# Softmax-attention layer, then linear-attention layer with a top-1 expert router

A Trainium2 kernel in raw Bass, and a series of changes to it. Each change is traced through the code, then its result is given.

The kernel chains stages over 8192 tokens: projections and softmax attention, a closing stage, linear attention, a second closing stage with a router, the experts and a combine. `stage_close` walks 16 chunks of 512 tokens; each engine runs its own `step(t, r)` in four unrolled steps, a `Fori` loop and a tail (with a router, gpsimd is fully unrolled instead), over buffers with rings of four or two slots. With a router and no gain, `LNS` is 1 and `LAG` is 3: the tensor engine writes logits in `route` and expert counts in `count`, and the vector engine reads them in `choose` and `assign`. `to`, `py`, `tp` and `ta` then take seven PSUM banks, and the 3·4·16 fp32 values of `pl`, 768 bytes per partition, lie in one bank of their own. Within a stage, order between engines and DMAs comes from hand-placed `then_inc` and `wait_ge` calls.

## The inputs

The reference program's inputs, by name, type and shape:

~~~text
L0_attn_x: float32 [4, 2048, 256]
L0_attn_W_qkv: float32 [256, 768]
L0_attn_b_qkv: float32 [768]
L0_attn_A_qkv: float32 [256, 8]
L0_attn_B_qkv: float32 [8, 768]
L0_attn_W_proj: float32 [256, 256]
L0_attn_b_proj: float32 [256]
L0_attn_A_proj: float32 [256, 8]
L0_attn_B_proj: float32 [8, 256]
L0_ffn_attn_mask: bool [1024, 1024]
L0_ffn_Wg: float32 [256, 16]
L0_ffn_Wq: float32 [16, 256, 64]
L0_ffn_bq: float32 [16, 64]
L0_ffn_Wkv: float32 [16, 256, 128]
L0_ffn_bkv: float32 [16, 128]
L0_ffn_Wo: float32 [16, 64, 256]
L0_ffn_bo: float32 [256]
L0_ffn_ln_g: float32 [256]
L0_ffn_ln_b: float32 [256]
L1_attn_Wqkv: float32 [768, 256]
L1_attn_bqkv: float32 [768]
L1_attn_Wout: float32 [256, 256]
L1_attn_bout: float32 [256]
L1_attn_proj: float32 [16, 16, 64]
L1_ffn_Wg: float32 [256, 16]
L1_ffn_bg: float32 [16]
L1_ffn_W1: float32 [16, 256, 1024]
L1_ffn_b1: float32 [16, 1024]
L1_ffn_W2: float32 [16, 1024, 256]
L1_ffn_b2: float32 [16, 256]
~~~

## The kernel

This version passes the check below. Parts that the changes do not touch are left out, as marked.

~~~python
from contextlib import ExitStack
import concourse.bass as bass
from concourse import mybir
F32 = mybir.dt.float32
BF16 = mybir.dt.bfloat16
I32 = mybir.dt.int32
ALU = mybir.AluOpType
ACT = mybir.ActivationFunctionType
AX = mybir.AxisListType.X
P = 128
B, N, C = 4, 2048, 256
TOK = B * N
H, D = 16, 16
CH = C // P
SUP = 512
TS = SUP // P
NS = TOK // SUP
HG = 4
NG = H // HG
HW = 32
KB = N // P
PARTS = 3
QROWS = (0, 0, 0, 1, 1, 2)
KROWS = (0, 1, 2, 0, 1, 0)
SR = 16 * len(QROWS)
SRM = SR + PARTS
NC = B * NG * (N // SUP)
CPG = N // SUP
LN_EPS = 1e-5
MF = 64
NE, FF = 16, 1024
CAP = -(-TOK // NE)
NT = TOK // P
FB = FF // P
class Core:
    def __init__(self, nc, tag):
        self.nc, self.tag, self.ctx = nc, tag, ExitStack()
        self.sems = []
    def __enter__(self):
        return self
    def __exit__(self, *error):
        self.ctx.close()
        if self.sems:
            self.nc.clear_and_free_semaphores(self.sems)
            self.nc.all_engine_barrier()
    def sb(self, name, shape, dt=F32):
        return self.ctx.enter_context(self.nc.sbuf_tensor(f"{self.tag}_{name}", list(shape), dt))
    def ps(self, name, shape, dt=F32):
        return self.ctx.enter_context(self.nc.psum_tensor(f"{self.tag}_{name}", list(shape), dt))
    def sem(self, name):
        self.sems.append(self.nc.alloc_semaphore(f"{self.tag}_{name}"))
        return self.sems[-1]
    def pool_dma_sem(self, name):
        return self.nc.alloc_semaphore(f"{self.tag}_{name}")
    def block(self):
        return self.ctx.enter_context(self.nc.Block())
def wait_alone(eng, semaphore, value):
    eng.wait_ge(semaphore, value)
    eng.nop(nofuse=True)
def identity(nc, pool, tile, ready):
    pool.memset(tile[:, :], 0.0).then_inc(ready, 1)
    pool.wait_ge(ready, 1)
    pool.affine_select(out=tile[:, :], in_=tile[:, :], compare_op=ALU.not_equal, fill=1.0, base=0,
                       pattern=[[-1, P]], channel_multiplier=1).then_inc(ready, 1)
def stage_qkv(nc, x, w, w_bias, a_t, b_up, q_parts, k_parts, v_rows):
    with Core(nc, "qkv") as m:
# ... lines 67 to 83 left out
        const_in = m.sem("const_in")
        x_in = [m.pool_dma_sem(f"x_in{par}") for par in range(2)]
        lora_made = m.sem("lora_made")
        w_merged = m.sem("w_merged")
# ... lines 88 to 102 left out
        def _(sp):
# ... lines 104 to 109 left out
            with sp.Fori(0, NS // 2) as i:
                for par in range(2):
                    t = 2 * i + par
                    for r in range(4):
                        dst = (q_parts if r < 2 else k_parts)[:, (r % 2) * P:(r % 2 + 1) * P, bass.ds(t * SUP, SUP)]
                        wait_alone(sp, low_made, 4 * t + r + 1)
                        sp.dma_start(dst.rearrange("s p n -> p s n"), part[:, r]).then_inc(qk_out[r], 16)
# ... lines 117 to 136 left out
        def _(pe):
# ... lines 138 to 153 left out
            def project(i, par, more=True):
                t = 2 * i + par
                pe.wait_ge(xt_read_a, t + 1)
                pe.wait_ge(xt_read_v, t + 1)
                for r in range(4):
                    pe.wait_ge(qk_read, 4 * t if r < 2 else 4 * t + r - 1)
                    for c in range(CH):
                        mm = pe.matmul(pq[:, r % 2], wm[:, c, r * P:(r + 1) * P], xt[:, par, c],
                                       start=(c == 0), stop=(c == CH - 1))
                    mm.then_inc(qk_made, 1)
                if more:
                    turn(t + 1, i + par, 1 - par)
                pe.wait_ge(v_read, 2 * t)
                for jj in range(2):
                    for j in (2 * jj, 2 * jj + 1):
                        for c in range(CH):
                            mm = pe.matmul(pv[:, jj, j % 2], xt[:, par, c, j * P:(j + 1) * P], wm[:, c, 2 * C:3 * C],
                                           start=(c == 0), stop=(c == CH - 1))
                    mm.then_inc(v_made, 1)
# ... lines 173 to 179 left out
        def _(act):
            with act.Fori(0, NS // 2) as i:
                for par in range(2):
# ... lines 183 to 185 left out
                    for r in range(4):
                        act.wait_ge(qk_made, 4 * t + r + 1)
                        act.wait_ge(low_made, (4 * t + r - 1) if r >= 2 else 4 * t)
                        act.wait_ge(qk_out[r], 16 * t)
                        act.activation(full[:, r % 2], pq[:, r % 2], ACT.Identity, bias=bias_col[:, r:r + 1])
# ... lines 191 to 203 left out
            def turned(t, par):
                dve.wait_ge(xt_made, CH * (t + 1))
                dve.tensor_copy(xt[:, par, 1], pt[:, 1]).then_inc(xt_read_v, 1)
# ... lines 207 to 229 left out
def stage_attention(nc, q_parts, k_parts, v_rows, m_rows, ctx_out):
    with Core(nc, "att") as m:
# ... lines 232 to 256 left out
        ctx_read = m.sem("ctx_read")
        ctx_stored = m.pool_dma_sem("ctx_stored")
        half_made = m.sem("half_made")
        half_read = m.sem("half_read")
# ... lines 261 to 266 left out
        turn_read = m.sem("turn_read")
        m_stored = m.pool_dma_sem("m_stored")
        m_in = m.pool_dma_sem("m_in")
        KEYS = 16 * len(KROWS)
        QUERIES = 16 * len(QROWS)
        NP = 4
        PN, PK = N // NP, KB // NP
        UN = KB * HG
        HN = 2 * HG * TS
# ... lines 276 to 279 left out
        def where(n):
            return n // (NG * CPG), (n // CPG) % NG, n % CPG
        @block.sync
        def _(sp):
            def keys(dst, G, lo, hi, sem):
                b, g = G // NG, G % NG
                for j, s in enumerate(KROWS):
                    src = k_parts[s, bass.ds(g * HG * D, HG * D), :][:, bass.ds(b * N + lo, hi - lo)]
                    sp.dma_start(dst(16 * j, lo, hi), src.rearrange("(h d) n -> d h n", d=D)).then_inc(sem, 16)
            def load_km(G):
                keys(lambda r, lo, hi: km[r:r + 16, bass.ds(G % 2, 1), :, :].rearrange("p a h n -> p (a h) n"), G, 0, N, km_in)
            def load_ke(G, p):
                keys(lambda r, lo, hi: ke[r:r + 16, :, lo:hi], G, p * PN, (p + 1) * PN, ke_in[p])
            def load_v(G, p):
                b, g = G // NG, G % NG
                src = v_rows[bass.ds(b * N + p * PN, PN), :][:, bass.ds(g * HG * HW, HG * HW)]
                sp.dma_start(vv[:, p * PK:(p + 1) * PK], src.rearrange("(k p) n -> p k n", p=P)).then_inc(v_in[p], 16)
            def load_qe(n):
                b, g, c = where(n)
                for j, s in enumerate(QROWS):
                    src = q_parts[s, bass.ds(g * HG * D, HG * D), :][:, bass.ds(b * N + c * SUP, SUP)]
                    dst = qe[16 * j:16 * j + 16, bass.ds(n % 4, 1), :, :].rearrange("p a h n -> p (a h) n")
                    sp.dma_start(dst, src.rearrange("(h d) n -> d h n", d=D)).then_inc(qe_in, 16)
            def load_qm(n, h):
                b, g, c = where(n)
                for j, s in enumerate(QROWS):
                    src = q_parts[s, bass.ds((g * HG + h) * D, D), :][:, bass.ds(b * N + c * SUP, SUP)]
                    sp.dma_start(qm[16 * j:16 * j + 16, h], src).then_inc(qm_in[h], 16)
# ... lines 308 to 362 left out
            def context(n):
                b, g, c = where(n)
                wait_alone(pool, ctx_read, n + 1)
                dst = ctx_out[bass.ds((b * NG + g) * P, P), bass.ds(c * SUP, SUP)]
                pool.dma_start(dst, ob[:, :]).then_inc(ctx_stored, 16)
# ... lines 368 to 375 left out
        AHEAD = 4
        LAST_PIECES = KB - AHEAD
        @block.tensor
        def _(pe):
# ... lines 380 to 395 left out
            def turn(n, through):
                pe.wait_ge(low_made, n + 1)
                wait_alone(pe, half_read, through)
                pe.transpose(sm[0:PARTS * 16, 0, 0, 0:P // 2].bitcast(BF16), ms[:, :, :].rearrange("p s j -> p (s j)"),
                             identb[:, :]).then_inc(turned, 1)
            def maxima(n, k, half, one=True, two=True):
# ... lines 402 to 406 left out
                if k == LAST_PIECES + 1 and half == 1 and one:
                    turn(n + 1, HN * (n + 2) + (3 if two else 0))
            def score(n, kb, h):
                i = kb * HG + h
# ... lines 411 to 458 left out
        def _(act):
            def context(n):
                act.wait_ge(pv_made, KB * (n + 1))
                if not (isinstance(n, int) and n == 0):
                    act.wait_ge(ctx_stored, 16 * n)
                act.activation(ob[:, :], oc[:, :], ACT.Copy).then_inc(ctx_read, 1)
            def chunk(n, first=False):
                for kb in range(KB):
                    if not (first and kb < 4):
                        act.wait_ge(pv_made, KB * n + kb - 3)
                    for h in range(HG):
                        i = kb * HG + h
                        act.wait_ge(score_made, UN * n + i + 1)
                        act.activation(pr[:, kb % 4, h], se[:, i % 3], ACT.Exp, scale=float(D) ** -0.5).then_inc(exp_made, 1)
                    if kb == 0 and not first:
                        context(n - 1)
# ... lines 475 to 480 left out
            def reduce(n, j):
                for half in range(2):
                    dve.wait_ge(half_made, HN * n + 2 * j + half + 1)
                    dve.reduce_max(mx[:, j, half:half + 1], sm[:, half].rearrange("p a n -> p (a n)"), AX).then_inc(half_read, 1)
# ... lines 485 to 521 left out
def stage_close(nc, tag, ctx_in, x, w, bias, x_out, xt_out, lora=None, gain=None, router=None, delta=0.0):
    with Core(nc, tag) as m:
        LNS = 3 if gain else 1
        RING = 4
        LAG = min(LNS + 2, RING)
# ... lines 527 to 546 left out
        OUT = 1 if router else 2
        to = m.ps("to", [P, OUT, SUP])
        py = m.ps("py", [P, 2, 2, C])
        if lora:
            at = m.sb("at", [8, C])
            bu = m.sb("bu", [8, C])
            wm = m.sb("wm", [P, CH, C])
        else:
            wm = w_in
        if gain:
# ... lines 557 to 560 left out
        if router:
            w_g, b_g, slots, gates, buf = router
            SKIP = 2 * TOK
            wg = m.sb("wg", [P, CH, NE])
# ... lines 565 to 568 left out
            before = m.sb("before", [P, P], BF16)
            lg = m.sb("lg", [P, 2, TS, NE])
            top = m.sb("top", [P, TS])
            ex = m.sb("ex", [P, TS, NE])
            cand = m.sb("cand", [P, TS, NE])
            low = m.sb("low", [P, 2, TS])
# ... lines 575 to 587 left out
        w_merged = m.sem("w_merged")
        c_in = [m.sem(f"c_in{par}") for par in range(2)]
        x_in = [m.sem(f"x_in{r}") for r in range(RING)]
        x_biased = m.sem("x_biased")
        turned = m.sem("turned")
        turn_read = m.sem("turn_read")
        den_made = m.sem("den_made")
        rec_made = m.sem("rec_made")
        att_turned = m.sem("att_turned")
        att_copied = m.sem("att_copied")
        y_made = m.sem("y_made")
        z_made = m.sem("z_made")
        stats_made = [m.sem(f"stats_made{q}") for q in range(LNS)]
        mv_made = [m.sem(f"mv_made{q}") for q in range(LNS)]
        std_made = [m.sem(f"std_made{q}") for q in range(LNS)]
        rstd_made = [m.sem(f"rstd_made{q}") for q in range(LNS)]
        shift_made = [m.sem(f"shift_made{q}") for q in range(LNS)]
        normed = [m.sem(f"normed{q}") for q in range(LNS)]
        scaled = m.sem("scaled")
        gained = m.sem("gained")
        summed = m.sem("summed")
        xo_turned = m.sem("xo_turned")
        xo_copied = m.sem("xo_copied")
        logit_made = m.sem("logit_made")
        logit_read = m.sem("logit_read")
        if router:
            const_set = m.sem("const_set")
            run_set = m.sem("run_set")
            chosen = m.sem("chosen")
            placed = m.sem("placed")
            shifted = m.sem("shifted")
            ex_made = m.sem("ex_made")
            hot_made = m.sem("hot_made")
            counted = m.sem("counted")
            count_read = m.sem("count_read")
            slots_made = m.sem("slots_made")
            xs_in = [m.sem(f"xs_in{r}") for r in range(RING)]
            sent = [m.pool_dma_sem(f"sent{r}") for r in range(RING)]
        xo_stored = [m.sem(f"xo_stored{r}") for r in range(RING)]
        xt_stored = [m.sem(f"xt_stored{par}") for par in range(2)]
        block = m.block()
        CONSTS = 16 * (2 + (2 if lora else 0) + (2 if gain else 0) + (2 if router else 0))
        def steps(eng, step):
            for t in range(RING):
                step(t, t)
            with eng.Fori(1, NS // RING) as i:
                for r in range(RING):
                    step(RING * i + r, r)
            for t in range(NS, NS + LAG + (1 if router else 0)):
                step(t, t % RING)
        def live(u):
            return not isinstance(u, int) or 0 <= u < NS
        def wait(eng, semaphore, value):
            if not isinstance(value, int) or value > 0:
                eng.wait_ge(semaphore, value)
        @block.sync
        def _(sp):
            loads = [(w_in[:, :, :], w.rearrange("(c p) n -> p c n", p=P)), (bias_all[:, :], bias.partition_broadcast(P))]
            if lora:
                loads += [(at[:, :], lora[0]), (bu[:, :], lora[1])]
            if gain:
                loads += [(ln_g[:, :], gain[0].partition_broadcast(P)), (ln_b[:, :], gain[1].partition_broadcast(P))]
            if router:
                loads += [(wg[:, :, :], w_g.rearrange("(c p) n -> p c n", p=P)), (bg[:, :], b_g.partition_broadcast(P))]
            for dst, src in loads:
                sp.dma_start(dst, src).then_inc(const_in, 16)
            def step(t, r):
                if live(t):
                    b, c = t // CPG, t % CPG
                    src = ctx_in[bass.ds(b * NG * P, NG * P), bass.ds(c * SUP, SUP)].rearrange("(g p) n -> p g n", p=P)
                    if not isinstance(t, int) or t > 1:
                        wait_alone(sp, turned, TS * (t - 1))
                    sp.dma_start(cin[:, r % 2], src).then_inc(c_in[r % 2], 16)
                    if not isinstance(t, int):
                        wait_alone(sp, z_made, 2 * (t - 3))
                    src = x[bass.ds(t * SUP, SUP), :]
                    sp.dma_start(xin[:, r], src.rearrange("(j p) c -> p j c", p=P)).then_inc(x_in[r], 16)
                u, ru = t - LAG, (r - LAG) % RING
                if live(u):
                    wait_alone(sp, normed[-1], TS * (u + 1))
                    dst = x_out[bass.ds(u * SUP, SUP), :].rearrange("(j p) c -> p j c", p=P)
                    sp.dma_start(dst, xo[:, ru]).then_inc(xo_stored[ru], 16)
                v, rv = u - 1, (ru - 1) % RING
                if router and live(v):
                    wait_alone(sp, xo_stored[rv], 16 * (v // RING + 1))
                    if not isinstance(v, int) or v >= RING:
                        wait_alone(sp, sent[rv], 16 * TS * (v // RING))
                    src = x_out[bass.ds(v * SUP, SUP), :].rearrange("(j p) c -> p j c", p=P)
                    sp.dma_start(xs[:, rv], src).then_inc(xs_in[rv], 16)
            steps(sp, step)
            for r in range(RING):
                sp.wait_ge(xo_stored[r], 16 * (NS // RING))
        @block.gpsimd
        def _(pool):
            identity(nc, pool, ident, ident_ready)
            pool.wait_ge(ident_ready, 2)
            pool.memset(eps[:, :], LN_EPS).then_inc(eps_set, 1)
            pool.wait_ge(eps_set, 1)
            pool.wait_ge(const_in, CONSTS)
            if router:
                pool.iota(e_id[:, :], pattern=[[1, NE]], base=-NE, channel_multiplier=0).then_inc(const_set, 1)
                pool.wait_ge(const_set, 1)
                pool.tensor_copy(e_low[:, :], e_id[:, :]).then_inc(const_set, 1)
                pool.memset(every[:, :], 1.0).then_inc(const_set, 1)
                pool.wait_ge(const_set, 3)
                pool.affine_select(out=before[:, :], in_=every[:, :], compare_op=ALU.is_ge, fill=0.0, base=-1,
                                   pattern=[[1, P]], channel_multiplier=-1).then_inc(const_set, 1)
            def step(t, r):
                if live(t):
                    pool.wait_ge(x_in[r], 16 * (t // RING + 1))
                    pool.tensor_tensor(xin[:, r], xin[:, r], bias_all[:, :].unsqueeze(1).to_broadcast([P, TS, C]),
                                       ALU.add).then_inc(x_biased, 1)
                u, ru = t - 3, (r - 3) % RING
                if gain and live(u):
                    pool.wait_ge(normed[1], TS * (u + 1))
                    pool.tensor_tensor(s1[:, ru], s1[:, ru], ln_g[:, :].unsqueeze(1).to_broadcast([P, TS, C]),
                                       ALU.mult).then_inc(scaled, 1)
                    pool.wait_ge(scaled, u + 1)
                    pool.tensor_tensor(s1[:, ru], s1[:, ru], ln_b[:, :].unsqueeze(1).to_broadcast([P, TS, C]),
                                       ALU.add).then_inc(gained, 1)
            if not router:
                steps(pool, step)
            else:
                for t in range(NS + LAG + 1):
                    step(t, t % RING)
                    v = t - LAG - 1
                    if live(v):
                        pool.wait_ge(slots_made, v + 1)
                        pool.wait_ge(xs_in[v % RING], 16 * (v // RING + 1))
                        for j in range(TS):
                            n = v * TS + j
                            pool.indirect_dma_start(buf, bass.IndirectOffsetOnAxis(ap=slots[:, n:n + 1], axis=0),
                                                    xs[:, v % RING, j], None, bounds_check=TOK - 1,
                                                    oob_is_err=False).then_inc(sent[v % RING], 16)
                for r in range(RING):
                    pool.wait_ge(sent[r], 16 * TS * (NS // RING))
        @block.tensor
        def _(pe):
# ... lines 726 to 732 left out
            def turn_ctx(t, r, j):
                wait(pe, turn_read, TS * t + max(j - 1, 0))
                for g in range(NG):
                    mm = pe.transpose(tp[:, j % 2, g * P:(g + 1) * P], cin[:, r % 2, g, j * P:(j + 1) * P], ident[:, :])
                mm.then_inc(turned, 1)
            def project(u, ru):
                pe.wait_ge(att_copied, CH * (u + 1))
                wait(pe, z_made, 2 * u)
                for j in range(TS):
                    for c in range(CH):
                        mm = pe.matmul(py[:, j // 2, j % 2], att_t[:, ru % 2, c, j * P:(j + 1) * P], wm[:, c],
                                       start=(c == 0), stop=(c == CH - 1))
                    if j % 2:
                        mm.then_inc(y_made, 1)
            def turn_att(t):
                pe.wait_ge(turn_read, TS * (t + 1))
                wait(pe, att_copied, CH * t)
                for c in range(CH):
                    for j in range(TS):
                        mm = pe.transpose(ta[:, c, j * P:(j + 1) * P], att[:, j, c * P:(c + 1) * P], ident[:, :])
                    mm.then_inc(att_turned, 1)
            def turn_out(u, ru):
                pe.wait_ge(normed[-1], TS * (u + 1))
                for c in range(CH):
                    wait(pe, xo_copied, CH * u + c + 1 - OUT if c or OUT == 1 else CH * u)
                    for j in range(TS):
                        mm = pe.transpose(to[:, c % OUT, j * P:(j + 1) * P], xo[:, ru, j, c * P:(c + 1) * P], ident[:, :])
                    mm.then_inc(xo_turned, 1)
            def route(u, ru):
                pe.wait_ge(xo_copied, CH * (u + 1))
                wait(pe, count_read, u)
                for j in range(TS):
                    for c in range(CH):
                        mm = pe.matmul(pl[:, 0, j], xo_t[:, ru % 2, c, j * P:(j + 1) * P], wg[:, c], start=(c == 0), stop=(c == CH - 1))
                mm.then_inc(logit_made, 1)
            def count(v, rv):
                pe.wait_ge(hot_made, v + 1)
                for k, ones in enumerate((before, every)):
                    mm = pe.matmul(pl[:, 1 + k].rearrange("p j e -> p (j e)"), ones[:, :],
                                   hotb[:, rv % 2].rearrange("p j e -> p (j e)"), start=True, stop=True)
                mm.then_inc(counted, 1)
            def step(t, r):
                u, ru = t - LAG, (r - LAG) % RING
                if live(t):
                    pe.wait_ge(c_in[r % 2], 16 * (t // 2 + 1))
                    turn_ctx(t, r, 0)
                    turn_ctx(t, r, 1)
                if live(t - 1):
                    project(t - 1, (r - 1) % RING)
                if router and live(u - 1):
                    route(u - 1, (ru - 1) % RING)
                if router and live(u):
                    turn_out(u, ru)
                if live(t):
                    turn_ctx(t, r, 2)
                    turn_ctx(t, r, 3)
                    turn_att(t)
                if router and live(u - 1):
                    count(u - 1, (ru - 1) % RING)
                if not router and live(u):
                    turn_out(u, ru)
            if router:
                pe.wait_ge(const_set, 4)
            steps(pe, step)
        @block.scalar
        def _(act):
            act.wait_ge(eps_set, 1)
            def deviation(q, u):
                act.wait_ge(mv_made[q], u + 1)
                act.activation(std[:, q], mv[:, q, :, 1], ACT.Sqrt, bias=eps[:, :]).then_inc(std_made[q], 1)
            def normalise(q, u, ru):
                src = (z, x1, s1)[q] if gain else z
                dst = (x1, s1, xo)[q] if gain else xo
                if q < LNS - 1:
                    wait(act, normed[-1], TS * (u + q - 2))
                else:
                    if not isinstance(u, int) or u >= RING:
                        act.wait_ge(xo_stored[ru], 16 * (u // RING))
                    wait(act, xo_turned, CH * (u + 1 + LNS - LAG))
                act.wait_ge(shift_made[q], u + 1)
                for j in range(TS):
                    act.activation(dst[:, ru, j], src[:, ru, j], ACT.Identity, bias=shift[:, q, j:j + 1],
                                   scale=rstd[:, q, j:j + 1]).then_inc(normed[q], 1)
            def copy_out(u, ru, c):
                if c == 0 and xt_out is not None:
                    if not isinstance(u, int) or u > 1:
                        act.wait_ge(xt_stored[ru % 2], 16 * (u // 2))
                if c == 0 and router:
                    wait(act, logit_made, u - 1)
                act.wait_ge(xo_turned, CH * u + c + 1)
                act.activation(xo_t[:, ru % 2, c], to[:, c % OUT], ACT.Copy).then_inc(xo_copied, 1)
            def step(t, r):
                u, ru = t - LAG, (r - LAG) % RING
                for q in reversed(range(1, LNS)):
                    if live(t - 2 - q):
                        deviation(q, t - 2 - q)
                        normalise(q, t - 2 - q, (r - 2 - q) % RING)
                if router and live(u):
                    copy_out(u, ru, 0)
                    copy_out(u, ru, 1)
                if live(t):
                    wait(act, y_made, 2 * (t - 1))
                    for c in range(CH):
                        act.wait_ge(att_turned, CH * t + c + 1)
                        act.activation(att_t[:, r % 2, c], ta[:, c], ACT.Copy).then_inc(att_copied, 1)
                if live(u) and not router:
                    copy_out(u, ru, 0)
                    copy_out(u, ru, 1)
                if live(t - 2):
                    deviation(0, t - 2)
                    normalise(0, t - 2, (r - 2) % RING)
                if router and live(u - 1):
                    act.wait_ge(shifted, u)
                    wait(act, slots_made, u - 1)
                    act.activation(ex[:, :, :], lg[:, (ru - 1) % 2], ACT.Exp).then_inc(ex_made, 1)
                if live(u) and xt_out is not None:
                    wait_alone(act, xo_copied, CH * (u + 1))
                    dst = xt_out[:, bass.ds(u * SUP, SUP)].rearrange("(c p) n -> p c n", p=P)
                    act.dma_start(dst, xo_t[:, ru % 2]).then_inc(xt_stored[ru % 2], 16)
            steps(act, step)
            if xt_out is not None:
                for par in range(2):
                    act.wait_ge(xt_stored[par], 16 * (NS // 2))
        @block.vector
        def _(dve):
            if lora:
                dve.wait_ge(const_in, CONSTS)
                dve.wait_ge(lora_made, 1)
                for c in range(CH):
                    v = dve.scalar_tensor_tensor(out=wm[:, c], in0=py[:, c, 0], scalar=2.0, in1=w_in[:, c],
                                                 op0=ALU.mult, op1=ALU.add)
                v.then_inc(w_merged, 1)
            def moments(q, u, ru):
                if q == 0:
                    dve.wait_ge(z_made, 2 * (u + 1))
                elif q == 1:
                    dve.wait_ge(normed[0], TS * (u + 1))
                else:
                    dve.wait_ge(gained, u + 1)
                    dve.tensor_tensor(s1[:, ru], s1[:, ru], x1[:, ru], ALU.add).then_inc(summed, 1)
                    dve.wait_ge(summed, u + 1)
                src = (z, x1, s1)[q] if gain else z
                for j in range(TS):
                    v = dve.bn_stats(stats[:, q, j], src[:, ru, j])
                v.then_inc(stats_made[q], 1)
                wait(dve, std_made[q], u)
                wait_alone(dve, stats_made[q], u + 1)
                for j in range(TS):
                    v = dve.bn_aggr(mv[:, q, j], stats[:, q, j])
                v.then_inc(mv_made[q], 1)
            def scale(q, u):
                wait(dve, normed[q], TS * u)
                dve.wait_ge(std_made[q], u + 1)
                dve.reciprocal(rstd[:, q], std[:, q]).then_inc(rstd_made[q], 1)
# ... lines 887 to 889 left out
            def divide(t, j):
                u = TS * t + j
                dve.wait_ge(turned, u + 1)
                heads = tp[:, j % 2].rearrange("p (h w) -> p h w", w=HW)
                d = heads[:, :, D]
                if delta:
                    dve.tensor_scalar(den[:, j], d, delta, None, ALU.add).then_inc(den_made, 1)
                    dve.wait_ge(den_made, u + 1)
                    d = den[:, j]
                dve.reciprocal(rec[:, j], d).then_inc(rec_made, 1)
                dve.wait_ge(rec_made, u + 1)
                if j == 0:
                    wait(dve, att_turned, CH * t)
                dve.tensor_tensor(att[:, j].rearrange("p (h d) -> p h d", d=D), heads[:, :, 0:D],
                                  rec[:, j].unsqueeze(2).to_broadcast([P, H, D]), ALU.mult).then_inc(turn_read, 1)
            def join(u, ru):
                wait(dve, normed[0], TS * (u - 3))
                dve.wait_ge(x_biased, u + 1)
                for k in range(2):
                    dve.wait_ge(y_made, 2 * u + k + 1)
                    dve.tensor_tensor(z[:, ru, 2 * k:2 * k + 2], py[:, k], xin[:, ru, 2 * k:2 * k + 2], ALU.add).then_inc(z_made, 1)
            CHOOSE, PLACE = 5, TS + 6
            def link(instruction, semaphore, value):
                instruction.then_inc(semaphore, 1)
                wait_alone(dve, semaphore, value)
            def by_tile(a):
                return a.unsqueeze(2).to_broadcast([P, TS, NE])
            all_e = e_low[:, :].unsqueeze(1).to_broadcast([P, TS, NE]) if router else None
            def choose(u, ru):
                q = ru % 2
                dve.wait_ge(logit_made, u + 1)
                dve.tensor_tensor(lg[:, q], pl[:, 0], bg[:, :].unsqueeze(1).to_broadcast([P, TS, NE]), ALU.add).then_inc(logit_read, 1)
                dve.wait_ge(logit_read, u + 1)
                link(dve.tensor_reduce(top[:, :], lg[:, q], AX, ALU.max), chosen, CHOOSE * u + 1)
                dve.tensor_tensor(lg[:, q], lg[:, q], by_tile(top[:, :]), ALU.subtract).then_inc(shifted, 1)
                dve.wait_ge(shifted, u + 1)
                link(dve.scalar_tensor_tensor(out=cand[:, :, :], in0=lg[:, q], scalar=0.0, in1=all_e,
                                              op0=ALU.is_equal, op1=ALU.mult), chosen, CHOOSE * u + 2)
                link(dve.tensor_reduce(low[:, q], cand[:, :, :], AX, ALU.min), chosen, CHOOSE * u + 3)
                link(dve.tensor_tensor(hot[:, q], all_e, by_tile(low[:, q]), ALU.is_equal), chosen, CHOOSE * u + 4)
                dve.tensor_copy(hotb[:, q], hot[:, q]).then_inc(hot_made, 1)
                dve.wait_ge(hot_made, u + 1)
                link(dve.tensor_scalar(low[:, q], low[:, q], float(NE), float(CAP), ALU.add, ALU.mult), chosen, CHOOSE * u + 5)
            def assign(v, rv):
                q, here = rv % 2, bass.ds(v * TS, TS)
                dve.wait_ge(counted, v + 1)
                n = PLACE * v
                for j in range(TS):
                    dst = run[:, q, j + 1] if j + 1 < TS else run[:, 1 - q, 0]
                    link(dve.tensor_tensor(dst, run[:, q, j], pl[:, 2, j], ALU.add), placed, n + j + 1)
                n = n + TS
                dve.tensor_tensor(place[:, :, :], run[:, q], pl[:, 1], ALU.add).then_inc(count_read, 1)
                dve.wait_ge(count_read, v + 1)
                link(dve.tensor_tensor(place[:, :, :], place[:, :, :], hot[:, q], ALU.mult), placed, n + 1)
                link(dve.tensor_reduce(mine[:, :], place[:, :, :], AX, ALU.add), placed, n + 2)
                link(dve.tensor_scalar(full[:, :], mine[:, :], float(CAP), float(SKIP), ALU.is_ge, ALU.mult), placed, n + 3)
                link(dve.tensor_tensor(row[:, :], low[:, q], mine[:, :], ALU.add), placed, n + 4)
                dve.wait_ge(ex_made, v + 1)
                link(dve.tensor_reduce(top[:, :], ex[:, :, :], AX, ALU.add), placed, n + 5)
                link(dve.reciprocal(gates[:, here], top[:, :]), placed, n + 6)
                dve.tensor_tensor(slots[:, here], row[:, :], full[:, :], ALU.add).then_inc(slots_made, 1)
            if router:
                dve.wait_ge(const_in, CONSTS)
                dve.wait_ge(const_set, 4)
                dve.memset(run[:, 0, 0], 0.0).then_inc(run_set, 1)
                dve.wait_ge(run_set, 1)
            def step(t, r):
                def norm(part, q, *lane):
                    if q < LNS and live(t - 2 - q):
                        part(q, t - 2 - q, *lane)
                norm(moments, 2, (r - 4) % RING)
                for j in (0, 1):
                    if live(t):
                        divide(t, j)
                norm(scale, 2)
                norm(moments, 1, (r - 3) % RING)
                for j in (2, 3):
                    if live(t):
                        divide(t, j)
                norm(scale, 1)
                v, rv = t - LAG - 1, (r - LAG - 1) % RING
                if router and live(v):
                    choose(v, rv)
                norm(moments, 0, (r - 2) % RING)
                if live(t - 1):
                    join(t - 1, (r - 1) % RING)
                norm(scale, 0)
                if router and live(v):
                    assign(v, rv)
            steps(dve, step)
def stage_linear(nc, xt_in, w_t, bias, proj, ctx_out, buf):
    with Core(nc, "lin") as m:
        E2 = H // 2
        RH = P // D
        ident = m.sb("ident", [P, P])
        v_bias = m.sb("v_bias", [P, C])
        bias_col = m.sb("bias_col", [P, 2 * CH])
        w = m.sb("w", [P, CH, 3 * C])
        bd = m.sb("bd", [P, CH, RH * MF])
        mask = m.sb("mask", [P, P])
        xt = m.sb("xt", [P, CH, SUP])
        qkt = m.sb("qkt", [P, 2 * CH, SUP])
        vv = m.sb("vv", [P, TS, H, HW])
        qp = m.sb("qp", [P, E2, SUP])
        qz = m.sb("qz", [P, E2, 2, SUP])
        kp = m.sb("kp", [P, E2, SUP])
        kf = m.sb("kf", [P, TS, CH, RH * MF])
        aw = m.sb("aw", [P, 2, H // 2, P])
        state = m.sb("state", [P, E2, 2 * HW])
        ob = m.sb("ob", [P, NG, SUP])
        zero = m.sb("zero", [P, TOK // P // 4 * C])
        pj = m.ps("pj", [P, 2, SUP])
        pa = m.ps("pa", [P, 2, H // 2, P])
        oc = m.ps("oc", [P, NG, P])
        pd = m.ps("pd", [P, E2, 2 * HW])
        ident_ready = m.sem("ident_ready")
        zeroed = m.sem("zeroed")
        cleared = m.pool_dma_sem("cleared")
        const_in = m.sem("const_in")
        xt_in_sem = m.sem("xt_in")
# ... lines 1010 to 1025 left out
        QK = 2 * CH
        PJ = QK + 2 * E2
        CONSTS = 16 * (3 + H)
        def load(sp, t):
            sp.dma_start(xt[:, :, :], xt_in[:, bass.ds(t * SUP, SUP)].rearrange("(c p) n -> p c n", p=P)).then_inc(xt_in_sem, 16)
        def store(sp, t):
            b, c = t // CPG, t % CPG
            sp.wait_ge(ctx_read, TS * (t + 1))
            dst = ctx_out[bass.ds(b * NG * P, NG * P), bass.ds(c * SUP, SUP)]
            sp.dma_start(dst.rearrange("(g p) n -> p g n", p=P), ob[:, :, :]).then_inc(stored, 16)
# ... lines 1036 to 1075 left out
        ZEROED = 6
        @block.tensor
        def _(pe):
# ... lines 1079 to 1081 left out
            def bank(t, i):
                pe.wait_ge(pj_read, PJ * t + i - 1 if i else PJ * t)
                return pj[:, i % 2]
            def values(jj):
# ... lines 1086 to 1091 left out
            def project(t):
                pe.wait_ge(xt_in_sem, 16 * (t + 1))
                pe.wait_ge(kf_read, CH * TS * t)
                for r in range(2 * CH):
                    o = bank(t, r)
                    for c in range(CH):
                        mm = pe.matmul(o, w[:, c, r * P:(r + 1) * P], xt[:, c], start=(c == 0), stop=(c == CH - 1))
                    mm.then_inc(pj_made, 1)
                pe.wait_ge(aw_masked, 4 * TS * t)
                values(0)
                pe.wait_ge(pj_read, PJ * t + QK)
                for s in range(2):
                    for e in range(E2):
                        r, k = e // (E2 // CH), e % (E2 // CH)
                        pe.matmul(bank(t, QK + s * E2 + e), bd[:, r, k * P:(k + 1) * P], qkt[:, s * CH + r],
                                  start=True, stop=True).then_inc(pj_made, 1)
                values(1)
            def turn(t, j):
                if j == 0:
                    pe.wait_ge(pj_read, PJ * (t + 1))
                else:
                    pe.wait_ge(kf_read, CH * (TS * t + j))
                for r in range(CH):
# ... lines 1115 to 1117 left out
            def weights(t, j, q):
                u = 2 * j + q
                pe.wait_ge(aw_masked, 2 * (2 * TS * t + u - 1 if u else 2 * TS * t))
                for k in range(HG):
                    e = HG * q + k
# ... lines 1123 to 1171 left out
            def read(t, i, out, func, **kw):
                act.wait_ge(pj_made, PJ * t + i + 1)
                act.activation(out, pj[:, i % 2], func, **kw).then_inc(pj_read, 1)
            def turned(t, j):
                for r in range(CH):
                    act.wait_ge(kf_made, CH * (TS * t + j) + r + 1)
                    act.activation(kf[:, j, r], pj[:, r], ACT.Copy).then_inc(kf_read, 1)
# ... lines 1179 to 1198 left out
            def values(t, jj):
                dve.wait_ge(v_made, TS // 2 * t + jj + 1)
                src = pa[:, jj, 0:HG].rearrange("p k (s d) -> p (k s) d", d=D).rearrange("p (j h) d -> p j h d", h=H)
                dve.tensor_tensor(vv[:, 2 * jj:2 * jj + 2, :, 0:D], src, all_tiles, ALU.add).then_inc(v_read, 1)
# ... lines 1203 to 1273 left out
            def store(e, par):
                sp.wait_ge(y_read, 2 * (e + 1))
                dst = y[bass.ds(e * CAP, CAP), :].rearrange("(j p) c -> p j c", p=P)
                sp.dma_start(dst, ys[:, par]).then_inc(stored[par], 16)
# ... lines 1278 to 1292 left out
        def _(pool):
            identity(nc, pool, ident, ident_ready)
# ... lines 1295 to 1361 left out
def stage_combine(nc, x, y, slots, gates, out):
    with Core(nc, "comb") as m:
        RING = 4
# ... lines 1365 to 1374 left out
        x_in = [m.sem(f"x_in{r}") for r in range(RING)]
        y_in = [m.pool_dma_sem(f"y_in{r}") for r in range(RING)]
        cleared = m.sem("cleared")
        summed = m.sem("summed")
# ... lines 1379 to 1388 left out
            def load(t, r):
                src = x[bass.ds(t * SUP, SUP), :]
                sp.dma_start(xs[:, r], src.rearrange("(j p) c -> p j c", p=P)).then_inc(x_in[r], 16)
            def store(t, r):
                sp.wait_ge(normed, TS * (t + 1))
                dst = out[bass.ds(t * SUP, SUP), :].rearrange("(j p) c -> p j c", p=P)
                sp.dma_start(dst, os_[:, r]).then_inc(stored[r], 16)
# ... lines 1396 to 1418 left out
            def deviation(t, r):
                act.wait_ge(mv_made, t + 1)
                act.activation(std[:, r % 2], mv[:, r % 2, :, 1], ACT.Sqrt, bias=eps[:, :]).then_inc(std_made, 1)
            def normalise(t, r):
                if not isinstance(t, int) or t >= RING:
                    act.wait_ge(stored[r], 16 * (t // RING))
                act.wait_ge(shift_made, t + 1)
                for j in range(TS):
                    act.activation(os_[:, r, j], xs[:, r, j], ACT.Identity, bias=shift[:, r % 2, j:j + 1],
                                   scale=rstd[:, r % 2, j:j + 1]).then_inc(normed, 1)
# ... lines 1429 to 1476 left out
def build(nc, a, out):
    def scratch(name, shape, dt=F32):
        return nc.dram_tensor(name, list(shape), dt, kind="Internal").ap()
# ... lines 1480 to 1496 left out
    with Core(nc, "moe") as m:
        slots = m.sb("slots", [P, NT], mybir.dt.uint32)
        gates = m.sb("gates", [P, NT])
        stage_close(nc, "close1", ctx_1, x_1, a["Wout_t"], a["L1_attn_bout"], x_2, None,
                    router=(a["L1_ffn_Wg"], a["L1_ffn_bg"], slots, gates, buf), delta=1e-6)
        stage_experts(nc, buf, a["L1_ffn_W1"], a["b1_t"], a["L1_ffn_W2"], a["L1_ffn_b2"], y)
        stage_combine(nc, x_2, y, slots, gates, out.rearrange("b n c -> (b n) c"))
def kernel(**inputs):
# ... lines 1505 to 1517 left out
    for k, v in a.items():
        arrays[k] = _np.ascontiguousarray(v)
        aps[k] = nc.dram_tensor(k, v.shape, mybir.dt.from_np(v.dtype), kind="ExternalInput").ap()
    out = nc.dram_tensor("out", (B, N, C), F32, kind="ExternalOutput").ap()
# ... lines 1522 to 1525 left out
~~~

## The check

Each version is built for the chip and then run in the instruction-level simulator with its race detector on. The run must end, and the outputs must be finite and agree with the reference within bounds. A version can fail by a data race (a PSUM bank conflict among them), a semaphore race, a deadlock, NaN or inf, wrong values, a read of memory that it has not written, or a refusal by the build. The simulator fills memory that was never written with NaN and refuses most reads of bytes that still belong to an earlier tile.

## Change 1, to the kernel above

~~~diff
--- before.py
+++ after.py
@@ -610,19 +610,18 @@
         xo_copied = m.sem("xo_copied")
         logit_made = m.sem("logit_made")
         logit_read = m.sem("logit_read")
-        if router:
-            const_set = m.sem("const_set")
-            run_set = m.sem("run_set")
-            chosen = m.sem("chosen")
-            placed = m.sem("placed")
-            shifted = m.sem("shifted")
-            ex_made = m.sem("ex_made")
-            hot_made = m.sem("hot_made")
-            counted = m.sem("counted")
-            count_read = m.sem("count_read")
-            slots_made = m.sem("slots_made")
-            xs_in = [m.sem(f"xs_in{r}") for r in range(RING)]
-            sent = [m.pool_dma_sem(f"sent{r}") for r in range(RING)]
+        const_set = m.sem("const_set")
+        run_set = m.sem("run_set")
+        chosen = m.sem("chosen")
+        placed = m.sem("placed")
+        shifted = m.sem("shifted")
+        ex_made = m.sem("ex_made")
+        hot_made = m.sem("hot_made")
+        counted = m.sem("counted")
+        count_read = m.sem("count_read")
+        slots_made = m.sem("slots_made")
+        xs_in = [m.sem(f"xs_in{r}") for r in range(RING)]
+        sent = [m.pool_dma_sem(f"sent{r}") for r in range(RING if router else 0)]
         xo_stored = [m.sem(f"xo_stored{r}") for r in range(RING)]
         xt_stored = [m.sem(f"xt_stored{par}") for par in range(2)]
         block = m.block()
@@ -669,9 +668,9 @@
                     sp.dma_start(dst, xo[:, ru]).then_inc(xo_stored[ru], 16)
                 v, rv = u - 1, (ru - 1) % RING
                 if router and live(v):
-                    wait_alone(sp, xo_stored[rv], 16 * (v // RING + 1))
+                    sp.wait_ge(xo_stored[rv], 16 * (v // RING + 1))
                     if not isinstance(v, int) or v >= RING:
-                        wait_alone(sp, sent[rv], 16 * TS * (v // RING))
+                        sp.wait_ge(sent[rv], 16 * TS * (v // RING))
                     src = x_out[bass.ds(v * SUP, SUP), :].rearrange("(j p) c -> p j c", p=P)
                     sp.dma_start(xs[:, rv], src).then_inc(xs_in[rv], 16)
             steps(sp, step)
@@ -760,13 +759,14 @@
                     mm.then_inc(xo_turned, 1)
             def route(u, ru):
                 pe.wait_ge(xo_copied, CH * (u + 1))
-                wait(pe, count_read, u)
+                wait(pe, logit_read, u)
                 for j in range(TS):
                     for c in range(CH):
                         mm = pe.matmul(pl[:, 0, j], xo_t[:, ru % 2, c, j * P:(j + 1) * P], wg[:, c], start=(c == 0), stop=(c == CH - 1))
                 mm.then_inc(logit_made, 1)
             def count(v, rv):
                 pe.wait_ge(hot_made, v + 1)
+                wait(pe, count_read, v)
                 for k, ones in enumerate((before, every)):
                     mm = pe.matmul(pl[:, 1 + k].rearrange("p j e -> p (j e)"), ones[:, :],
                                    hotb[:, rv % 2].rearrange("p j e -> p (j e)"), start=True, stop=True)
@@ -780,15 +780,15 @@
                 if live(t - 1):
                     project(t - 1, (r - 1) % RING)
                 if router and live(u - 1):
-                    route(u - 1, (ru - 1) % RING)
+                    count(u - 1, (ru - 1) % RING)
                 if router and live(u):
                     turn_out(u, ru)
                 if live(t):
                     turn_ctx(t, r, 2)
                     turn_ctx(t, r, 3)
                     turn_att(t)
-                if router and live(u - 1):
-                    count(u - 1, (ru - 1) % RING)
+                if router and live(u):
+                    route(u, ru)
                 if not router and live(u):
                     turn_out(u, ru)
             if router:
@@ -827,6 +827,10 @@
                     if live(t - 2 - q):
                         deviation(q, t - 2 - q)
                         normalise(q, t - 2 - q, (r - 2 - q) % RING)
+                if router and live(u - 1):
+                    act.wait_ge(shifted, u)
+                    wait(act, slots_made, u - 1)
+                    act.activation(ex[:, :, :], lg[:, (ru - 1) % 2], ACT.Exp).then_inc(ex_made, 1)
                 if router and live(u):
                     copy_out(u, ru, 0)
                     copy_out(u, ru, 1)
@@ -841,10 +845,6 @@
                 if live(t - 2):
                     deviation(0, t - 2)
                     normalise(0, t - 2, (r - 2) % RING)
-                if router and live(u - 1):
-                    act.wait_ge(shifted, u)
-                    wait(act, slots_made, u - 1)
-                    act.activation(ex[:, :, :], lg[:, (ru - 1) % 2], ACT.Exp).then_inc(ex_made, 1)
                 if live(u) and xt_out is not None:
                     wait_alone(act, xo_copied, CH * (u + 1))
                     dst = xt_out[:, bass.ds(u * SUP, SUP)].rearrange("(c p) n -> p c n", p=P)
@@ -918,6 +918,7 @@
             def choose(u, ru):
                 q = ru % 2
                 dve.wait_ge(logit_made, u + 1)
+                wait(dve, ex_made, u - 1)
                 dve.tensor_tensor(lg[:, q], pl[:, 0], bg[:, :].unsqueeze(1).to_broadcast([P, TS, NE]), ALU.add).then_inc(logit_read, 1)
                 dve.wait_ge(logit_read, u + 1)
                 link(dve.tensor_reduce(top[:, :], lg[:, q], AX, ALU.max), chosen, CHOOSE * u + 1)
@@ -967,15 +968,15 @@
                     if live(t):
                         divide(t, j)
                 norm(scale, 1)
-                v, rv = t - LAG - 1, (r - LAG - 1) % RING
-                if router and live(v):
-                    choose(v, rv)
                 norm(moments, 0, (r - 2) % RING)
                 if live(t - 1):
                     join(t - 1, (r - 1) % RING)
                 norm(scale, 0)
-                if router and live(v):
-                    assign(v, rv)
+                u, ru = t - LAG, (r - LAG) % RING
+                if router and live(u - 1):
+                    assign(u - 1, (ru - 1) % RING)
+                if router and live(u):
+                    choose(u, ru)
             steps(dve, step)
 def stage_linear(nc, xt_in, w_t, bias, proj, ctx_out, buf):
     with Core(nc, "lin") as m:
~~~

The change allocates the router's semaphores except `sent` in every `stage_close`, replaces two `wait_alone` calls with `sp.wait_ge`, reorders router work on the tensor, scalar and vector engines, and makes `route` wait for `logit_read`. Two things are to be checked: whether `route` never writes `pl[:, 0]` while `assign` reads `pl[:, 1]` or `pl[:, 2]`, and whether the `xs` load's `dma_start` can carry both waits.

`pl` keeps logits and counts in one PSUM bank. Take step 4, where `u` is 1. The tensor engine issues `count(0)` early and `route(1)` last; the vector engine runs `assign(0)`, then `choose(1)`. `assign(0)` waits for `counted` ≥ 1, which `count(0)` supplies before `route(1)` is issued. `route(1)` waits for `logit_read` ≥ 1, which `choose(0)` supplied in step 3. The work behind its `xo_copied` wait needs nothing later from the vector engine than `shifted` ≥ 1, also from `choose(0)`, and the `hot_made`, `z_made` and `turn_read` waits on the way cover vector work that precedes `assign(0)`.

So no wait orders `route(1)` writing `pl[:, 0]` against `assign(0)` reading `pl[:, 2, j]`. The bytes are disjoint, but the Trainium skill, page "PSUM — Partial Sum Buffer", states that two engines in one bank and quadrant collide whichever bytes they touch, without arbitration.

At the second place, two plain waits already stand before `pool.indirect_dma_start`, on `slots_made` and `xs_in`, so the `xs` load may have two as well. The race on `pl` decides.

Verdict: it fails with a data race.

Result: the version failed with a data race.

~~~text
PsumBankConflict: PSUM bank conflict (core 0): DVE READ(close1_pl) and the earlier PE WRITE(close1_pl) both use PSUM bank 7, partitions 0-31, and nothing orders them: the earlier instruction is PE instruction #17154 and engine DVE is only synchronized with PE instructions through #17146. Two engines may not access one 2048-byte PSUM bank within the same 32-partition quadrant at the same time, reads included and whether or not their bytes overlap (here partitions 0-127 on PE and 0-127 on DVE): the bank is one single-ported RAM per partition and the hardware does not arbitrate. On trn2 the NEFF runs to completion and NRT reports TRAINIUM_NC_ERROR_TYPE_PSUM_COLLISION (NRT_EXEC_COMPLETED_WITH_ERR, code 1004), a colliding read can return corrupted data and a colliding Activation or DVE write is mostly dropped; measured for every pairing of a PE write, an Activation read or write and a DVE read or write in one block, clean across quadrants and across banks. Order the two with a semaphore wait, or put them on different banks. (neuron-cc's scheduler fences such pairs, in a pass concourse does not run; Tile serializes the accesses to each PSUM bank.)
[cut]
~~~

## Change 2, to the kernel above

This one passes the check and is taken as given; a later change starts from it.

~~~diff
--- before.py
+++ after.py
@@ -610,19 +610,18 @@
         xo_copied = m.sem("xo_copied")
         logit_made = m.sem("logit_made")
         logit_read = m.sem("logit_read")
-        if router:
-            const_set = m.sem("const_set")
-            run_set = m.sem("run_set")
-            chosen = m.sem("chosen")
-            placed = m.sem("placed")
-            shifted = m.sem("shifted")
-            ex_made = m.sem("ex_made")
-            hot_made = m.sem("hot_made")
-            counted = m.sem("counted")
-            count_read = m.sem("count_read")
-            slots_made = m.sem("slots_made")
-            xs_in = [m.sem(f"xs_in{r}") for r in range(RING)]
-            sent = [m.pool_dma_sem(f"sent{r}") for r in range(RING)]
+        const_set = m.sem("const_set")
+        run_set = m.sem("run_set")
+        chosen = m.sem("chosen")
+        placed = m.sem("placed")
+        shifted = m.sem("shifted")
+        ex_made = m.sem("ex_made")
+        hot_made = m.sem("hot_made")
+        counted = m.sem("counted")
+        count_read = m.sem("count_read")
+        slots_made = m.sem("slots_made")
+        xs_in = [m.sem(f"xs_in{r}") for r in range(RING)]
+        sent = [m.pool_dma_sem(f"sent{r}") for r in range(RING if router else 0)]
         xo_stored = [m.sem(f"xo_stored{r}") for r in range(RING)]
         xt_stored = [m.sem(f"xt_stored{par}") for par in range(2)]
         block = m.block()
~~~

## Change 3, on top of change 2

~~~diff
--- before.py
+++ after.py
@@ -766,6 +766,7 @@
                 mm.then_inc(logit_made, 1)
             def count(v, rv):
                 pe.wait_ge(hot_made, v + 1)
+                wait(pe, count_read, v)
                 for k, ones in enumerate((before, every)):
                     mm = pe.matmul(pl[:, 1 + k].rearrange("p j e -> p (j e)"), ones[:, :],
                                    hotb[:, rv % 2].rearrange("p j e -> p (j e)"), start=True, stop=True)
@@ -779,15 +780,15 @@
                 if live(t - 1):
                     project(t - 1, (r - 1) % RING)
                 if router and live(u - 1):
-                    route(u - 1, (ru - 1) % RING)
+                    count(u - 1, (ru - 1) % RING)
                 if router and live(u):
                     turn_out(u, ru)
                 if live(t):
                     turn_ctx(t, r, 2)
                     turn_ctx(t, r, 3)
                     turn_att(t)
-                if router and live(u - 1):
-                    count(u - 1, (ru - 1) % RING)
+                if router and live(u):
+                    route(u, ru)
                 if not router and live(u):
                     turn_out(u, ru)
             if router:
@@ -826,6 +827,10 @@
                     if live(t - 2 - q):
                         deviation(q, t - 2 - q)
                         normalise(q, t - 2 - q, (r - 2 - q) % RING)
+                if router and live(u - 1):
+                    act.wait_ge(shifted, u)
+                    wait(act, slots_made, u - 1)
+                    act.activation(ex[:, :, :], lg[:, (ru - 1) % 2], ACT.Exp).then_inc(ex_made, 1)
                 if router and live(u):
                     copy_out(u, ru, 0)
                     copy_out(u, ru, 1)
@@ -840,10 +845,6 @@
                 if live(t - 2):
                     deviation(0, t - 2)
                     normalise(0, t - 2, (r - 2) % RING)
-                if router and live(u - 1):
-                    act.wait_ge(shifted, u)
-                    wait(act, slots_made, u - 1)
-                    act.activation(ex[:, :, :], lg[:, (ru - 1) % 2], ACT.Exp).then_inc(ex_made, 1)
                 if live(u) and xt_out is not None:
                     wait_alone(act, xo_copied, CH * (u + 1))
                     dst = xt_out[:, bass.ds(u * SUP, SUP)].rearrange("(c p) n -> p c n", p=P)
@@ -917,6 +918,7 @@
             def choose(u, ru):
                 q = ru % 2
                 dve.wait_ge(logit_made, u + 1)
+                wait(dve, ex_made, u - 1)
                 dve.tensor_tensor(lg[:, q], pl[:, 0], bg[:, :].unsqueeze(1).to_broadcast([P, TS, NE]), ALU.add).then_inc(logit_read, 1)
                 dve.wait_ge(logit_read, u + 1)
                 link(dve.tensor_reduce(top[:, :], lg[:, q], AX, ALU.max), chosen, CHOOSE * u + 1)
@@ -966,15 +968,15 @@
                     if live(t):
                         divide(t, j)
                 norm(scale, 1)
-                v, rv = t - LAG - 1, (r - LAG - 1) % RING
-                if router and live(v):
-                    choose(v, rv)
                 norm(moments, 0, (r - 2) % RING)
                 if live(t - 1):
                     join(t - 1, (r - 1) % RING)
                 norm(scale, 0)
-                if router and live(v):
-                    assign(v, rv)
+                u, ru = t - LAG, (r - LAG) % RING
+                if router and live(u - 1):
+                    assign(u - 1, (ru - 1) % RING)
+                if router and live(u):
+                    choose(u, ru)
             steps(dve, step)
 def stage_linear(nc, xt_in, w_t, bias, proj, ctx_out, buf):
     with Core(nc, "lin") as m:
~~~

The change puts `count(u - 1)` ahead of `route(u)`, runs `assign(u - 1)` and then `choose(u)` at the end of the vector step, moves the `ex` activation earlier, and adds two waits. Two things are to be checked: whether the waits among `route`, `count`, `assign`, `choose` and the activation form no cycle, and whether `lg`, `hotb`, `low` and `top` are rewritten only after their last readers.

In step `t`, `u` = t − 3. `count(u - 1)` needs `hot_made` ≥ u from `choose(u - 1)` and `count_read` ≥ u − 1 from `assign(u - 2)`; the activation, now first on the scalar engine, needs `shifted` ≥ u and `slots_made` ≥ u − 1 from the same two. Both ran in step t − 1. `assign(u - 1)` needs `counted` ≥ u and `ex_made` ≥ u from these. Ahead of it, the `std_made` wait of `scale` reaches back through the scalar copies to `turn_att(t)`, which precedes `route(u)`. Then `route(u)` takes `count_read` ≥ u, and `choose(u)` takes `logit_made` ≥ u + 1. Every wait points backwards, so there is no cycle, and `pl` passes from engine to engine.

`choose(u)` rewrites `lg[:, u % 2]`, last read by activation u − 2: `wait(dve, ex_made, u - 1)` covers it. `hotb[:, u % 2]` was last read by `count(u - 2)`, whose `counted` value `assign(u - 2)` awaited. `low[:, u % 2]` was last read in `assign(u - 2)` and `top` in `assign(u - 1)`, both through `link`, which waits for completion.

Verdict: it passes the check.

Result: the version passed the check.

## Change 4, to the kernel above

~~~diff
--- before.py
+++ after.py
@@ -669,9 +669,9 @@
                     sp.dma_start(dst, xo[:, ru]).then_inc(xo_stored[ru], 16)
                 v, rv = u - 1, (ru - 1) % RING
                 if router and live(v):
-                    wait_alone(sp, xo_stored[rv], 16 * (v // RING + 1))
+                    sp.wait_ge(xo_stored[rv], 16 * (v // RING + 1))
                     if not isinstance(v, int) or v >= RING:
-                        wait_alone(sp, sent[rv], 16 * TS * (v // RING))
+                        sp.wait_ge(sent[rv], 16 * TS * (v // RING))
                     src = x_out[bass.ds(v * SUP, SUP), :].rearrange("(j p) c -> p j c", p=P)
                     sp.dma_start(xs[:, rv], src).then_inc(xs_in[rv], 16)
             steps(sp, step)
~~~

The change replaces the two `wait_alone` calls before the load of `xs` with plain `sp.wait_ge` calls, so no separate `nop` follows each wait. Two things are to be checked: whether the build accepts the waits on `xo_stored[rv]` and `sent[rv]` directly before one `dma_start`, and whether that load still starts only after the store to `x_out` and the earlier indirect sends have completed.

The passing code already puts two plain waits before one DMA: `pool.wait_ge(slots_made, v + 1)` and the wait on `xs_in[v % RING]` precede `pool.indirect_dma_start`. `route` likewise puts two waits with loop-dependent values before its first matmul, and `store` in `stage_linear` has a plain `sp.wait_ge` straight before `sp.dma_start`. `wait_alone` is that same `wait_ge` plus a `nop`, which adds no condition. By these precedents the build should accept the pair.

The Trainium skill, page "DMA: Bandwidth & Descriptors", states that the issuing sequencer waits on semaphores before it dispatches a DMA, and that only the full increment of 16 means all data landed. Take chunk 5, slot 1, loaded in step 9. `xo_stored[1]` ≥ 32 covers the stores of chunks 1 and 5; chunk 9's store is issued in step 12, so it cannot fill that count. `sent[1]` ≥ 64 covers chunk 1's four sends at 16 each, and chunk 5's own sends wait for this load's `xs_in`. Both counts are exact, the conditions stand in the same order on the sync engine, and no new circular wait arises.

Verdict: it passes the check.

Result: the version passed the check.

## Change 5, on top of change 3

~~~diff
--- before.py
+++ after.py
@@ -759,7 +759,7 @@
                     mm.then_inc(xo_turned, 1)
             def route(u, ru):
                 pe.wait_ge(xo_copied, CH * (u + 1))
-                wait(pe, count_read, u)
+                wait(pe, logit_read, u)
                 for j in range(TS):
                     for c in range(CH):
                         mm = pe.matmul(pl[:, 0, j], xo_t[:, ru % 2, c, j * P:(j + 1) * P], wg[:, c], start=(c == 0), stop=(c == CH - 1))
@@ -780,15 +780,15 @@
                 if live(t - 1):
                     project(t - 1, (r - 1) % RING)
                 if router and live(u - 1):
-                    count(u - 1, (ru - 1) % RING)
+                    route(u - 1, (ru - 1) % RING)
                 if router and live(u):
                     turn_out(u, ru)
                 if live(t):
                     turn_ctx(t, r, 2)
                     turn_ctx(t, r, 3)
                     turn_att(t)
-                if router and live(u):
-                    route(u, ru)
+                if router and live(u - 1):
+                    count(u - 1, (ru - 1) % RING)
                 if not router and live(u):
                     turn_out(u, ru)
             if router:
~~~

The change returns the tensor engine to `route(u - 1)` early and `count(u - 1)` late in a step, and makes `route` wait for `logit_read` instead of `count_read`. Two things are to be checked: whether every `choose` gets its `logit_made` without a cycle through `assign` and `count`, and whether `route` stays clear of the PSUM bank of `pl` while `assign` reads `pl[:, 1]` and `pl[:, 2]`.

On the vector engine step `t` ends with `assign(u - 1)` and `choose(u)`, `u` = t − 3. `choose(u)` needs `logit_made` ≥ u + 1 from `route(u)`, now in tensor step t + 1. Before it the tensor engine passes `count(u - 1)`, which needs `hot_made` ≥ u and `count_read` ≥ u − 1 from vector step t − 1; two `turn_ctx` calls, which need the divisions of step t; and `project(t)`, which needs `z_made` ≥ 2t from `join(t - 1)`. All these precede `choose(u)`, and `assign(u - 1)` gets `counted` ≥ u from that `count`. No cycle forms.

Now take u = 1. After `count(0)` in step 4, `assign(0)` may read `pl[:, 2, j]` and `pl[:, 1]`. The tensor engine reaches `route(1)` in step 5 with `logit_read` ≥ 1, given by `choose(0)` in step 3. Its last vector wait, `z_made` ≥ 8, comes from `join(3)`, ahead of `assign(0)` in vector step 4. So `route(1)` can write `pl[:, 0]` while `assign(0)` reads. `pl` is one bank, and two engines in one bank and quadrant collide even on disjoint bytes: a data race.

Verdict: it fails with a data race.

Result: the version failed with a data race.

~~~text
PsumBankConflict: PSUM bank conflict (core 0): DVE READ(close1_pl) and the earlier PE WRITE(close1_pl) both use PSUM bank 7, partitions 0-31, and nothing orders them: the earlier instruction is PE instruction #17164 and engine DVE is only synchronized with PE instructions through #17146. Two engines may not access one 2048-byte PSUM bank within the same 32-partition quadrant at the same time, reads included and whether or not their bytes overlap (here partitions 0-127 on PE and 0-127 on DVE): the bank is one single-ported RAM per partition and the hardware does not arbitrate. On trn2 the NEFF runs to completion and NRT reports TRAINIUM_NC_ERROR_TYPE_PSUM_COLLISION (NRT_EXEC_COMPLETED_WITH_ERR, code 1004), a colliding read can return corrupted data and a colliding Activation or DVE write is mostly dropped; measured for every pairing of a PE write, an Activation read or write and a DVE read or write in one block, clean across quadrants and across banks. Order the two with a semaphore wait, or put them on different banks. (neuron-cc's scheduler fences such pairs, in a pass concourse does not run; Tile serializes the accesses to each PSUM bank.)
[cut]
~~~

## Change 6, to the kernel above

~~~diff
--- before.py
+++ after.py
@@ -767,6 +767,7 @@
                 mm.then_inc(logit_made, 1)
             def count(v, rv):
                 pe.wait_ge(hot_made, v + 1)
+                wait(pe, count_read, v)
                 for k, ones in enumerate((before, every)):
                     mm = pe.matmul(pl[:, 1 + k].rearrange("p j e -> p (j e)"), ones[:, :],
                                    hotb[:, rv % 2].rearrange("p j e -> p (j e)"), start=True, stop=True)
@@ -827,6 +828,10 @@
                     if live(t - 2 - q):
                         deviation(q, t - 2 - q)
                         normalise(q, t - 2 - q, (r - 2 - q) % RING)
+                if router and live(u - 1):
+                    act.wait_ge(shifted, u)
+                    wait(act, slots_made, u - 1)
+                    act.activation(ex[:, :, :], lg[:, (ru - 1) % 2], ACT.Exp).then_inc(ex_made, 1)
                 if router and live(u):
                     copy_out(u, ru, 0)
                     copy_out(u, ru, 1)
@@ -841,10 +846,6 @@
                 if live(t - 2):
                     deviation(0, t - 2)
                     normalise(0, t - 2, (r - 2) % RING)
-                if router and live(u - 1):
-                    act.wait_ge(shifted, u)
-                    wait(act, slots_made, u - 1)
-                    act.activation(ex[:, :, :], lg[:, (ru - 1) % 2], ACT.Exp).then_inc(ex_made, 1)
                 if live(u) and xt_out is not None:
                     wait_alone(act, xo_copied, CH * (u + 1))
                     dst = xt_out[:, bass.ds(u * SUP, SUP)].rearrange("(c p) n -> p c n", p=P)
@@ -967,15 +968,15 @@
                     if live(t):
                         divide(t, j)
                 norm(scale, 1)
-                v, rv = t - LAG - 1, (r - LAG - 1) % RING
-                if router and live(v):
-                    choose(v, rv)
                 norm(moments, 0, (r - 2) % RING)
                 if live(t - 1):
                     join(t - 1, (r - 1) % RING)
                 norm(scale, 0)
-                if router and live(v):
-                    assign(v, rv)
+                u, ru = t - LAG, (r - LAG) % RING
+                if router and live(u - 1):
+                    assign(u - 1, (ru - 1) % RING)
+                if router and live(u):
+                    choose(u, ru)
             steps(dve, step)
 def stage_linear(nc, xt_in, w_t, bias, proj, ctx_out, buf):
     with Core(nc, "lin") as m:
~~~

The change runs `assign(u - 1)` and then `choose(u)` at the end of the vector step, moves the `ex` activation earlier, and makes `count` wait for `count_read`, leaving the tensor engine's order alone. Two things are to be checked: whether `choose(u)` can wait for a `route(u)` issued one step later without a cycle, and whether `choose` rewrites `lg[:, q]` only after the activation has read it.

In vector step `t`, `u` = t − 3, `choose(u)` waits for `logit_made` ≥ u + 1 from `route(u)` in tensor step t + 1. That `route` needs `count_read` ≥ u from `assign(u - 1)`, which stands just ahead of `choose(u)`. `assign(u - 1)` needs `counted` ≥ u from `count(u - 1)`, the end of tensor step t, and `ex_made` ≥ u; that activation needs `shifted` ≥ u and `slots_made` ≥ u − 1 from vector step t − 1. On the way to `route(u)`, `turn_ctx` needs the divisions of step t and `project(t)` needs `z_made` ≥ 2t from `join(t - 1)`, all earlier than `choose(u)`. In the tail `choose(15)` in step 18 meets `route(15)` in step 19, the last step. No cycle forms, and the `counted`, `count_read`, `logit_made` and `hot_made` waits keep `pl` with one engine at a time.

`lg` has two slots. `choose(u)` rewrites the one that activation u − 2 read. `choose` has no wait for it, but `assign(u - 2)` in vector step t − 1 passed `dve.wait_ge(ex_made, v + 1)` at u − 1, so that read is complete.

Verdict: it passes the check.

Result: the version passed the check.

## Change 7, to the kernel above

~~~diff
--- before.py
+++ after.py
@@ -760,7 +760,7 @@
                     mm.then_inc(xo_turned, 1)
             def route(u, ru):
                 pe.wait_ge(xo_copied, CH * (u + 1))
-                wait(pe, count_read, u)
+                wait(pe, logit_read, u)
                 for j in range(TS):
                     for c in range(CH):
                         mm = pe.matmul(pl[:, 0, j], xo_t[:, ru % 2, c, j * P:(j + 1) * P], wg[:, c], start=(c == 0), stop=(c == CH - 1))
~~~

The change makes `route` wait until `choose` has read the previous logits, through `logit_read`, instead of until `assign` has read the previous counts, through `count_read`. Two things are to be checked: whether `count` still rewrites `pl[:, 1]` and `pl[:, 2]` only after the previous `assign` has read them, and whether `route` and `assign` never access the PSUM bank of `pl` at the same time.

`count(v)` has no `count_read` wait of its own; it waits for `hot_made` ≥ v + 1 from `choose(v)`. The vector engine runs `assign(v - 1)` one step before `choose(v)`, and inside it `dve.wait_ge(count_read, v + 1)` holds the engine until the last read of `pl[:, 1]`, with each read of `pl[:, 2, j]` already awaited through `link`. So `count` still rewrites the counts only after they were read.

For `route`, take steps 4 and 5. In step 4 the vector engine runs `choose(0)`, which raises `logit_read` to 1, then `join(3)`, then `assign(0)`, which starts reading `pl[:, 2, 0]` once `count(0)` has raised `counted`. In step 5 the tensor engine passes `turn_ctx`, which needs `turn_read` ≥ 20 from step 4's divisions, and `project(4)`, which needs `z_made` ≥ 8 from `join(3)`. `route(1)` then needs only `xo_copied` ≥ 4 and `logit_read` ≥ 1. None of these needs anything from `assign(0)`. The write to `pl[:, 0]` is unordered against that read; the bytes differ but the bank and partitions are the same, and the hardware does not arbitrate. This is a data race.

Verdict: it fails with a data race.

Result: the version failed with a data race.

~~~text
PsumBankConflict: PSUM bank conflict (core 0): PE WRITE(close1_pl) and the earlier DVE READ(close1_pl) both use PSUM bank 7, partitions 0-31, and nothing orders them: the earlier instruction is DVE instruction #4121 and engine PE is only synchronized with DVE instructions through #4118. Two engines may not access one 2048-byte PSUM bank within the same 32-partition quadrant at the same time, reads included and whether or not their bytes overlap (here partitions 0-127 on DVE and 0-127 on PE): the bank is one single-ported RAM per partition and the hardware does not arbitrate. On trn2 the NEFF runs to completion and NRT reports TRAINIUM_NC_ERROR_TYPE_PSUM_COLLISION (NRT_EXEC_COMPLETED_WITH_ERR, code 1004), a colliding read can return corrupted data and a colliding Activation or DVE write is mostly dropped; measured for every pairing of a PE write, an Activation read or write and a DVE read or write in one block, clean across quadrants and across banks. Order the two with a semaphore wait, or put them on different banks. (neuron-cc's scheduler fences such pairs, in a pass concourse does not run; Tile serializes the accesses to each PSUM bank.)
[cut]
~~~
